# A change to a kernel

A Trainium2 kernel in raw Bass. Each change is traced through the code before it is run; then its result is given, and at the end why.

## The inputs

The reference program's inputs, by name, type and shape:

~~~text
x: float32 [4, 512, 256]
ctx_2048: float32 [4, 1601, 512]
mask_BxS2_if0: int32 [4, 1601]
L0_xattn_W_in: float32 [256, 256]
L0_xattn_b_in: float32 [256]
L0_xattn_g_res: float32 [256]
L0_xattn_g_init: float32 [512]
L0_ffn_gate_w: float32 [256, 8]
L0_ffn_w1: float32 [8, 256, 1024]
L0_ffn_w3: float32 [8, 256, 1024]
L0_ffn_w2: float32 [8, 1024, 256]
~~~

## The kernel

This version passes the check below. Parts that the changes do not touch are left out, as marked.

~~~python
import math
from contextlib import ExitStack
import numpy as np
import concourse.bass as bass
from concourse import mybir
P = 128
B, S, D = 4, 512, 256
S2, CD = 1601, 512
E, F = 8, 1024
T = B * S
TPB = S // P
PAIRS = TPB // 2
KD, KF = D // P, F // P
HALF = F // 2
EPS_LN, EPS_RMS, EPS_LOGP = 1e-5, 1e-5, 1e-3
BLOCKS = (2 * T + E * (P - 1) + E - 1) // P
assert BLOCKS == 39
STEP_PAIRS = BLOCKS // 2
TABLE = 1 + 2 * STEP_PAIRS + 3
PREV_BIT = 3
F_CHUNK, F_W2, F_W3, F_LOAD, F_RUN = (1 << n for n in range(6, 11))
CHUNK_BIT = 11
OUT_INIT = 32
CH = -(-S2 // P)
FULL = S2 // CH
RAW_SEM = 48
def build(nc, x, ctx, lens, w_in, b_in, g_res, g_init, gate_w, w1, w3, w2, out):
    f32, f32r, bf16 = mybir.dt.float32, mybir.dt.float32r, mybir.dt.bfloat16
    i32, u8, u32 = mybir.dt.int32, mybir.dt.uint8, mybir.dt.uint32
    ALU, ACT, AX = mybir.AluOpType, mybir.ActivationFunctionType, mybir.AxisListType
# ... lines 31 to 36 left out
    with stack:
        def sb(name, shape, dtype, on=stack):
            return on.enter_context(nc.sbuf_tensor(name, shape, dtype))
        def sem(name):
            return stack.enter_context(nc.semaphore(name))
        z_dram = nc.dram_tensor("z_rows", (T + P, D), f32, kind="Internal").ap()
        depool_dram = [nc.dram_tensor(f"depool_rows{b}", (S, D), f32, kind="Internal").ap() for b in range(B)]
# ... lines 44 to 57 left out
        UP = 2 * KD * F
        RAW = UP + KF * D
        raw = sb("raw", [P, 2, RAW], f32)
        raw_up = raw[:, :, 0:UP].rearrange("p s (m k f) -> p s m k f", m=2, k=KD)
        raw_dn = raw[:, :, UP:RAW].rearrange("p s (k d) -> p s k d", k=KF)
        raw_chunk = raw[:, :, :].rearrange("p s (m c) -> p (s m) c", m=3)
        with ExitStack() as early:
            batch = sb("batch", [P, 4, TPB, D], f32, early)
            hn, hnT, zT = batch[:, 0], [batch[:, 1], batch[:, 2]], batch[:, 3]
            N_LIST = 2 * B * TPB
            lists = batch[:, :, :, :].rearrange("p n j d -> p (n j d)").bitcast(bf16)
            hi_idx, hi_w = (lists[:, a:a + N_LIST * v * TABLE].rearrange("p (n v c) -> p n v c", v=v, c=TABLE)
                            for a, v in ((0, 2), (N_LIST * 2 * TABLE, 3)))
        hT = sb("hT", [P, 2, 2, KF, P], f32r)
# ... lines 72 to 87 left out
        split = sb("split", [P, 2, 2, RAW], f32r)
        up_hi, up_lo = (split[:, :, n, 0:UP].rearrange("p s (m k f) -> p s m k f", m=2, k=KD) for n in range(2))
        split_chunk = split[:, :, :, :].rearrange("p s n (m c) -> p (s n m) c", m=3)
        dn_hi, dn_lo = (split[:, :, n, UP:RAW].rearrange("p s (k d) -> p s k d", k=KF) for n in range(2))
# ... lines 92 to 127 left out
        NBC = B * CH
# ... lines 129 to 152 left out
        word = sb("word", [P, 1], f32)
# ... lines 154 to 164 left out
        bank = [stack.enter_context(nc.psum_tensor(f"bank{n}", [P, HALF], f32)) for n in range(8)]
# ... lines 166 to 172 left out
        p_idx = bank[7][:, 256:256 + 2 * TABLE]
        p_w = bank[5][:, 0:3 * TABLE]
        p_word = bank[4][0:1, 0:TABLE]
        p_win = bank[2]
# ... lines 177 to 180 left out
        names = """lens_in small_in consts keep_ready bytes_ready iota_ready wT_ready scan_ready prefix_ready
# ... lines 182 to 188 left out
            blocks_ready bf16_ready idx_ready z_rows tbl_step table_ready
            raw_first raw_ready hi_ready lo_first lo_ready x1_rows added_rows
            up0_done up1_done silu0_done silu1_done h0_done h1_done th0_done th1_done
            hT0hi_ready hT0lo_ready hT1hi_ready hT1lo_ready xT_done xThi_ready xTlo_ready
# ... lines 193 to 201 left out
        def pair(t, n):
            return t[:, 2 * n:2 * n + 2, :].rearrange("p j d -> p (j d)")
        def raw_load(eng, e, slot, signal, parts=(0, 1, 2)):
            for m in parts:
                to = raw_dn[:, ds(slot, 1)] if m == 2 else raw_up[:, ds(slot, 1), m]
                eng.dma_start(to, (w1, w3, w2)[m][ds(e, 1)].rearrange("o (k p) n -> p (o k) n", p=P))\
                   .then_inc(signal, 16)
        def step_word(eng, i):
            entry, top = table[0:1, ds(i, 1)], (3 << CHUNK_BIT) - 1
            if eng is nc.tensor:
                return eng.value_load(entry).with_bounds(min_val=0, max_val=top)
            return eng.value_load(entry, min_val=0, max_val=top)
        def expert(word):
            return word & (E - 1)
        def chunk_of(word):
            return (word >> CHUNK_BIT).with_bounds(min_val=0, max_val=2)
        def expert_before(word):
            return (word >> PREV_BIT) & (E - 1)
        def settle(eng):
            eng.sem_inc(s[f"settled_{'pool' if eng is nc.gpsimd else 'sp'}"], 1)
        def over_steps(eng, body):
            body(0, 0, 0, step_word(eng, 0))
            with eng.Fori(0, STEP_PAIRS) as pair:
                word = step_word(eng, pair * 2 + 1)
                with eng.If(word & F_RUN):
                    body(pair * 2 + 1, 1, pair, word)
                    word = step_word(eng, pair * 2 + 2)
                    with eng.If(word & F_RUN):
                        body(pair * 2 + 2, 0, pair + 1, word)
        def block_count(eng):
            eng.wait_ge(s["blocks_ready"], 1)
            return eng.value_load(blocks_i[:, :], min_val=E, max_val=BLOCKS)
        def at_end(eng, blocks, drain):
            with eng.If(blocks & 1):
                drain(blocks - 1, 0)
            with eng.If((blocks + 1) & 1):
                drain(blocks - 1, 1)
        def split_hi(act, raw3, m):
            act.activation(split_chunk[:, ds(raw3 * 2 + m, 1)], raw_chunk[:, ds(raw3 + m, 1)], ACT.Copy)\
               .then_inc(s["hi_ready"], 1)
        def split_lo(dve, e, raw3, m, signal="lo_ready"):
            dve.wait_ge(s["hi_ready"], e * 3 + m + 1)
            dve.tensor_tensor(split_chunk[:, ds(raw3 * 2 + m + 3, 1)], raw_chunk[:, ds(raw3 + m, 1)],
                              split_chunk[:, ds(raw3 * 2 + m, 1)].bitcast(f32), ALU.subtract)\
               .then_inc(s[signal], 1)
        @block.sync
        def _(sp):
# ... lines 249 to 253 left out
            def load_ctx(b):
                sp.dma_start(ctx_sb[:, b % 2], ctx[b, 0:S, :].rearrange("(j p) d -> p j d", p=P))\
                  .then_inc(ctx_in[b], 16)
            def load_x(b):
                sp.dma_start(x_all[:, b * TPB:(b + 1) * TPB, :], x[b].rearrange("(j p) d -> p j d", p=P))\
                  .then_inc(x_in[b], 16)
# ... lines 260 to 274 left out
            for k in range(B + 2):
                if k >= 2:
                    b = k - 2
                    sp.wait_ge(s["x1_ready"], PAIRS * (b + 1))
                    sp.dma_start(out[b * S:(b + 1) * S, :].rearrange("(j p) d -> p j d", p=P),
                                 x_all[:, b * TPB:(b + 1) * TPB, :]).then_inc(s["x1_rows"], 16)
                if k + 2 < B:
                    sp.wait_ge(s["hp_ready"], TPB * (k + 1))
                    sp.wait_ge(s["sq_ready"], TPB * (k + 1))
                    load_ctx(k + 2)
                if k < B:
                    sp.wait_ge(s["dep_ready"], PAIRS * (k + 1))
                    sp.dma_start(depool_dram[k].rearrange("(j p) d -> p j d", p=P), dep)\
                      .then_inc(dep_rows[k], 16)
                if k >= 2:
                    sp.wait_ge(s["z_ready"], TPB * (b + 1))
                    sp.dma_start(z_dram[b * S:(b + 1) * S, :].rearrange("(j p) d -> p j d", p=P), z[:, b % 2])\
                      .then_inc(z_out[b], 16)
                for e, m in parts[max(k - 1, 0):k] if k < B + 1 else parts[k - 1:]:
                    raw_load(sp, e, e, s["raw_ready"] if e else s["raw_first"], (m,))
            sp.wait_ge(s["lo_first"], 3)
            sp.wait_ge(s["raw_ready"], RAW_SEM)
            sp.wait_ge(s["xT_done"], 1)
            raw_load(sp, 2, 0, s["raw_ready"])
            sp.wait_ge(s["table_ready"], 1)
            def step(i, q, half, word):
                with sp.If(word & F_LOAD):
                    e = expert(word).with_bounds(min_val=0, max_val=E - 4)
                    sp.wait_ge(s["lo_ready"], e * 3 + 6)
                    settle(sp)
                    sp.wait_ge(s["raw_ready"], RAW_SEM * (e + 2))
                    settle(sp)
                    raw_load(sp, e + 3, (e + 1) & 1, s["raw_ready"])
            over_steps(sp, step)
        @block.gpsimd
        def _(pool):
            pool.memset(ident[:, :], 0.0).then_inc(s["affine_step"], 1)
            pool.memset(tri[:, :], 1.0).then_inc(s["affine_step"], 1)
            pool.memset(decayT[:, :], 0.0).then_inc(s["affine_step"], 1)
            pool.iota(iota_i, pattern=[[1, P]], base=0, channel_multiplier=0).then_inc(s["affine_step"], 1)
            pool.iota(ids_i, pattern=[[P, T // P + 1]], base=1, channel_multiplier=1)\
                .then_inc(s["affine_step"], 1)
            pool.memset(neg_half[:, :], -0.5).then_inc(s["affine_step"], 1)
            pool.wait_ge(s["affine_step"], 6)
            pool.affine_select(out=ident[:, :], in_=ident[:, :], compare_op=ALU.not_equal, fill=1.0,
                               base=0, pattern=[[-1, P]], channel_multiplier=1).then_inc(s["consts"], 1)
            pool.affine_select(out=tri[:, :], in_=tri[:, :], compare_op=ALU.is_gt, fill=0.0,
                               base=0, pattern=[[1, P]], channel_multiplier=-1).then_inc(s["consts"], 1)
            for k, v in enumerate(decay):
                if k:
                    pool.wait_ge(s["affine_step"], 6 + k)
                pool.affine_select(out=decayT[:, :], in_=decayT[:, :], compare_op=ALU.not_equal, fill=v,
                                   base=-k, pattern=[[1, 2 * P]], channel_multiplier=-1)\
                    .then_inc(s["affine_step"], 1)
            def pad_out():
                pool.wait_ge(s["pad_ready"], 1)
                for n in range(2):
                    pool.dma_start(out[T + n * P // 2:T + (n + 1) * P // 2, :], zeros[0:P // 2, :])\
                        .then_inc(s["added_rows"], OUT_INIT // 2)
            def pow1(b):
                pool.wait_ge(s["vin_ready"], 2 * (b + 1))
                pool.tensor_tensor(rs[:, b % 2], vin[:, :], neg_half[:, :], ALU.pow).then_inc(s["rs_ready"], 1)
            def gather(b):
                pool.wait_ge(s["plug_ready"], 1)
                pool.wait_ge(dep_rows[b], 16)
                if b >= 2:
                    pool.wait_ge(s["xd_ready"], b - 1)
                for j in range(TPB):
                    n = b * TPB + j
                    pool.indirect_dma_start(dg[:, b % 2, j, :], None, depool_dram[b][:, :],
                                            bass.IndirectOffsetOnAxis(ap=plugi[:, n:n + 1], axis=0))\
                        .then_inc(dg_in[b], 16)
            def pow2(b):
                pool.wait_ge(s["vin2_ready"], b + 1)
                pool.tensor_tensor(rs2[:, :], vin2[:, :], neg_half[:, 0:TPB], ALU.pow)\
                    .then_inc(s["rs2_ready"], 1)
            for k in range(B + 2):
                if k < B:
                    pow1(k)
                if k == 0:
                    pad_out()
                if 1 <= k <= B:
                    gather(k - 1)
                if k >= 2:
                    pow2(k - 2)
            split_lo(pool, 0, 0, 0, "lo_first")
            split_lo(pool, 0, 0, 1, "lo_first")
            pool.wait_ge(s["hi_step"], 1)
            pool.wait_ge(s["bf16_ready"], 14)
            half = slice(0, B * TPB)
            pool.tensor_tensor(hi_idx[:, half, 1, :], hi_eq[:, half, :],
                               tiles_b[:, half].unsqueeze(2).broadcast_to([P, B * TPB, TABLE]), ALU.mult)\
                .then_inc(s["tile_step"], 1)
            split_lo(pool, 0, 0, 2, "lo_first")
            def block_rows(i, q):
                pool.wait_ge(s["gidx_ready"], i + 1)
                settle(pool)
                pool.indirect_dma_start(xblk[:, q, :], None, z_dram[:, :],
                                        bass.IndirectOffsetOnAxis(ap=gidx[:, q:q + 1], axis=0))\
                    .then_inc(blk_in[q], 16)
            def add_rows(i, q):
                pool.wait_ge(s["y_ready"], i + 2)
                pool.wait_ge(s["added_rows"], OUT_INIT + 16 * i)
                settle(pool)
                pool.indirect_dma_start(out[:, :], bass.IndirectOffsetOnAxis(ap=itok[:, q:q + 1], axis=0),
                                        yblk[:, q, :], None, compute_op=ALU.add).then_inc(s["added_rows"], 16)
            pool.wait_ge(s["z_rows"], 16)
            for b in range(B):
                pool.wait_ge(z_out[b], 16)
            pool.wait_ge(s["sq_ready"], B * TPB)
            block_rows(0, 0)
            block_rows(1, 1)
            blocks = block_count(pool)
            pool.wait_ge(s["table_ready"], 1)
            pool.wait_ge(s["xT_done"], 1)
            block_rows(2, 0)
            pool.wait_ge(s["x1_rows"], 16 * B)
            def step(i, q):
                pool.wait_ge(s["xT_done"], i + 2)
                block_rows(i + 3, 1 - q)
                if not isinstance(i, int):
                    add_rows(i - 1, 1 - q)
            step(0, 0)
            with pool.Fori(0, STEP_PAIRS) as pair:
                with pool.If(step_word(pool, pair * 2 + 1) & F_RUN):
                    step(pair * 2 + 1, 1)
                    with pool.If(step_word(pool, pair * 2 + 2) & F_RUN):
                        step(pair * 2 + 2, 0)
            at_end(pool, blocks, add_rows)
            pool.wait_ge(s["added_rows"], OUT_INIT + blocks * 16)
            settle(pool)
            for q in range(2):
                pool.wait_ge(blk_in[q], ((blocks + 4 - q) >> 1) * 16)
                settle(pool)
        @block.scalar
        def _(act):
            def squares(b):
                act.wait_ge(ctx_in[b], 16)
                for j in range(TPB):
                    n = b * TPB + j
                    if n >= 2:
                        act.wait_ge(s["sq_ready"], n - 1)
                    act.activation(xblk[:, n % 2, :].bitcast(bf16), ctx_sb[:, b % 2, j, :], ACT.Square,
                                   accum_out=sumsq[:, b % 2, j:j + 1]).then_inc(s["sq_ready"], 1)
            def norm_first(b):
                act.wait_ge(s["nb1_ready"], b + 1)
                for j in range(TPB):
                    if b >= 1:
                        act.wait_ge(s["tn_ready"], TPB * b)
                    act.activation(hn[:, j, :], x_all[:, b * TPB + j, :], ACT.Identity,
                                   scale=rs[:, b % 2, TPB + j:TPB + j + 1], bias=nb1[:, j:j + 1])\
                       .then_inc(s["hn_ready"], 1)
            def transposed_first(b):
                if b >= 2:
                    act.wait_ge(s["hmm_ready"], TPB * (b - 1))
                for n in range(PAIRS):
                    act.wait_ge(s["tn_ready"], b * TPB + 2 * n + 2)
                    act.activation(pair(hnT[b % 2], n), pT[n][:, :], ACT.Copy)\
                       .then_inc(s["hnT_ready"], 1)
            def norm_second(b):
                act.wait_ge(s["nb2_ready"], b + 1)
                if b >= 2:
                    act.wait_ge(z_out[b - 2], 16)
                    act.wait_ge(s["tz_ready"], TPB * (b - 1))
                for j in range(TPB):
                    act.activation(z[:, b % 2, j, :], x_all[:, b * TPB + j, :], ACT.Identity,
                                   scale=rs2[:, j:j + 1], bias=nb2[:, j:j + 1]).then_inc(s["z_ready"], 1)
            def transposed_second(b):
                if b >= 1:
                    act.wait_ge(s["logit_mm"], b)
                for n in range(PAIRS):
                    act.wait_ge(s["tz_ready"], b * TPB + 2 * n + 2)
                    act.activation(pair(zT, n), pT[n][:, :], ACT.Copy)\
                       .then_inc(s["zT_ready"], 1)
            def exp_gap(b):
                act.wait_ge(s["gap_ready"], b + 1)
                act.activation(egap[:, :], gap[:, :], ACT.Exp).then_inc(s["egap_ready"], 1)
            squares(0)
            for k in range(B + 3):
# ... lines 454 to 478 left out
            def xT(i, q):
                act.wait_ge(s["xT_done"], i + 1)
                act.activation(xT_hi[:, q], p_xT, ACT.Copy).then_inc(s["xThi_ready"], 1)
            def hT(i, q, half):
                act.wait_ge(s[f"th{half}_done"], i + 1)
                act.activation(hT_hi[:, q, half * KF // 2:(half + 1) * KF // 2], p_hT[half][:, :], ACT.Copy)\
                   .then_inc(s[f"hT{half}hi_ready"], 1)
            def silu(i, half):
                act.wait_ge(s[f"up{half}_done"], i + 1)
                act.activation(gact[:, half * HALF:(half + 1) * HALF], p_gate[half][:, :], ACT.Silu)\
                   .then_inc(s[f"silu{half}_done"], 1)
            def y(i, q):
                act.wait_ge(s["y_done"], i + 1)
                act.wait_ge(s["added_rows"], OUT_INIT + 16 * (i - 1))
                act.wait_ge(s["meta_ready"], i + 1)
                act.activation(yblk[:, q, :], p_y, ACT.Copy, scale=wtok[:, q:q + 1]).then_inc(s["y_ready"], 1)
            def step(i, q, half, word):
                later = not isinstance(i, int) or i > 0
                silu(i, 0)
                if later:
                    hT(i - 1, 1 - q, 1)
                xT(i + 1, 1 - q)
                silu(i, 1)
                hT(i, q, 0)
                with act.If(word & F_CHUNK):
                    e = expert(word)
                    act.wait_ge(s["raw_ready"], RAW_SEM * (e + 1))
                    raw3 = ((e + 1) & 1) * 3
                    split_hi(act, raw3, chunk_of(word))
                    with act.If(word & F_W2):
                        with act.If(word & F_W3):
                            split_hi(act, raw3, 1)
                        if later:
                            act.wait_ge(s["y_done"], i)
                        split_hi(act, raw3, 2)
                if later:
                    y(i - 1, 1 - q)
            def drain(i, q):
                hT(i, q, 1)
                y(i, q)
            act.sem_inc(s["y_ready"], 1)
            blocks = block_count(act)
            xT(0, 0)
# ... lines 522 to 524 left out
        def _(dve):
# ... lines 526 to 601 left out
            def position(b):
                if b >= 2:
                    dve.wait_ge(s["count_ready"], b - 1)
                dve.tensor_tensor(onehot_lo[:, b % 2], iota_f[:, :].unsqueeze(1).broadcast_to([P, CH, P]),
                                  low[:, b * CH:(b + 1) * CH].unsqueeze(2).broadcast_to([P, CH, P]),
                                  ALU.is_equal).then_inc(s["onehot_ready"], 1)
            def plugs():
                dve.wait_ge(s["count_ready"], B)
                dve.tensor_scalar(bmask[:, :, :].rearrange("p b j -> p (b j)"), p_count, 0.5, None, ALU.is_gt)\
                   .then_inc(s["bmask_ready"], 1)
            def plugs_end():
                dve.wait_ge(s["plugmm_ready"], 1)
                dve.tensor_scalar(plugf[:, :, :].rearrange("p b j -> p (b j)"), p_plug, -1.0, 0.0, ALU.add, ALU.max)\
                   .then_inc(s["bmask_ready"], 1)
                dve.wait_ge(s["bmask_ready"], 2)
                dve.tensor_scalar(plugi[:, :], plugf[:, :, :].rearrange("p b j -> p (b j)"), float(S2 - 1), None,
                                  ALU.min).then_inc(s["plug_ready"], 1)
# ... lines 619 to 647 left out
            def depooled(b):
                if b >= 1:
                    dve.wait_ge(dep_rows[b - 1], 16)
                for n in range(PAIRS):
                    dve.wait_ge(s["depmm_ready"], b * TPB + 2 * n + 2)
                    dve.tensor_tensor(dep[:, 2 * n:2 * n + 2, :], pD[n][:, :].rearrange("p (j d) -> p j d", d=D),
                                      bin_[:, :].unsqueeze(1).broadcast_to([P, 2, D]), ALU.add)\
                       .then_inc(s["dep_ready"], 1)
# ... lines 656 to 676 left out
            def norm_second(b):
                dve.wait_ge(s["rs2_ready"], b + 1)
                dve.scalar_tensor_tensor(nb2[:, :], mv2[:, :, 0], -1.0, rs2[:, :], ALU.mult, ALU.mult)\
                   .then_inc(s["nb2_ready"], 1)
            def route(b):
# ... lines 682 to 687 left out
                for j in range(TPB):
                    dve.max_index(topi[:, j, :], top[:, j, :], logits[:, j, :]).then_inc(s["topi_ready"], 1)
                dve.tensor_tensor(gap[:, :], top[:, :, 1], top[:, :, 0], ALU.subtract).then_inc(s["gap_ready"], 1)
                dve.wait_ge(s["topi_ready"], TPB * (b + 1))
                if b >= 1:
                    dve.wait_ge(s["oh_ready"], b)
                dve.tensor_copy(topf[:, :, :], topi[:, :, 0:2].rearrange("p j r -> p r j")).then_inc(s["topf_ready"], 1)
                dve.wait_ge(s["topf_ready"], b + 1)
                tiles = slice(b * TPB, (b + 1) * TPB)
                dve.tensor_tensor(oh[:, :, tiles, :], iota_f[:, 0:E].unsqueeze(1).unsqueeze(1)
                                  .broadcast_to([P, 2, TPB, E]),
# ... lines 699 to 703 left out
            def places(b):
                tiles = slice(b * TPB, (b + 1) * TPB)
                dve.wait_ge(s["egap_ready"], b + 1)
                dve.tensor_scalar(den[:, :], egap[:, :], 1.0, None, ALU.add).then_inc(s["den_ready"], 1)
# ... lines 708 to 733 left out
            def place_rows(b):
                tiles = slice(b * TPB, (b + 1) * TPB)
                dve.wait_ge(s["rank_ready"], 4 * (b + 1))
                for r in range(2):
                    dve.tensor_tensor(lo_hot[:, r * B * TPB + b * TPB:r * B * TPB + (b + 1) * TPB, :],
                                      iota_f[:, :].unsqueeze(1).broadcast_to([P, TPB, P]),
                                      rank_lo[:, r, tiles].unsqueeze(2).broadcast_to([P, TPB, P]),
                                      ALU.is_equal).then_inc(s["lohot_ready"], 1)
            def scale_win():
                dve.wait_ge(s["small_in"], 16 * 5)
                dve.wait_ge(s["wT_ready"], 1)
                for k in range(KD):
                    dve.tensor_scalar(win[:, k, :], p_win[:, k * D:(k + 1) * D], gres[:, k:k + 1], None, ALU.mult)\
                       .then_inc(s["gw_ready"], 1)
# ... lines 748 to 789 left out
            def tbl(ins):
                count[0] += 1
                ins.then_inc(s["tbl_step"], 1)
                dve.wait_ge(s["tbl_step"], count[0])
# ... lines 794 to 798 left out
            tbl(dve.tensor_tensor_scan(cum[:, :], ones[:, 0:E], nblk[:, :], 0.0, ALU.mult, ALU.add))
            tbl(dve.tensor_tensor(start[:, :], cum[:, :], nblk[:, :], ALU.subtract))
            dve.wait_ge(s["count_ready"], B)
            tbl(dve.tensor_tensor(startm, oh[:, :, :, :].rearrange("p r j e -> p (r j) e"),
# ... lines 803 to 808 left out
            dve.wait_ge(s["ids_ready"], 1)
            halves = [slice(r * B * TPB, (r + 1) * B * TPB) for r in range(2)]
            full3 = [P, B * TPB, TABLE]
            for r, half in enumerate(halves):
# ... lines 813 to 824 left out
            for n in range(3):
# ... lines 826 to 828 left out
                if n < 2:
                    dve.wait_ge(s["part_step"], 2 * n + 1)
                    dve.tensor_tensor(rests[n + 1], rests[n], w_parts[:, n, :], ALU.subtract)\
                       .then_inc(s["part_step"], 1)
            dve.wait_ge(s["list_mm"], 1)
            dve.tensor_copy(number[:, :], p_idx[:, 0:TABLE]).then_inc(s["idx_step"], 1)
            dve.wait_ge(s["idx_step"], 1)
            dve.scalar_tensor_tensor(number[:, :], p_idx[:, TABLE:2 * TABLE], float(P), number[:, :],
                                     ALU.mult, ALU.add).then_inc(s["idx_step"], 1)
            dve.wait_ge(s["idx_step"], 2)
            dve.scalar_tensor_tensor(unused[:, :], number[:, :], 0.0, ids_f[:, B * TPB:B * TPB + 1]
                                     .broadcast_to([P, TABLE]), ALU.is_equal, ALU.mult).then_inc(s["idx_step"], 1)
            dve.wait_ge(s["idx_step"], 3)
            dve.scalar_tensor_tensor(idx_all[:, :], number[:, :], -1.0, unused[:, :], ALU.add, ALU.add)\
               .then_inc(s["idx_ready"], 1)
            dve.wait_ge(s["idx_ready"], 1)
            dve.tensor_copy(gidx[:, :], idx_all[:, 0:2]).then_inc(s["gidx_ready"], 2)
            dve.tensor_copy(blocks_i[:, :], cum[0:1, E - 1:E]).then_inc(s["blocks_ready"], 1)
            at = ids_f[:, 0:1]
            done, last_, done_blocks, done_before = (stepm[:, n, :] for n in range(4))
            dve.tensor_scalar(done, cum[:, :], at, None, ALU.is_lt).then_inc(s["fields_ready"], 1)
            dve.tensor_scalar(last_, cum[:, :], at, None, ALU.is_equal).then_inc(s["fields_ready"], 1)
            dve.scalar_tensor_tensor(done_blocks, cum[:, :], at, nblk[:, :], ALU.is_lt, ALU.mult)\
               .then_inc(s["fields_ready"], 1)
            dve.tensor_scalar(done_before, cum[:, :], -1.0, at, ALU.subtract, ALU.is_lt)\
               .then_inc(s["fields_ready"], 1)
            dve.wait_ge(s["fields_ready"], 4)
            dve.tensor_reduce(steps[:, :], stepm[:, :, :], AX.X, ALU.add).then_inc(s["fields_ready"], 1)
            dve.wait_ge(s["fields_ready"], 5)
            e_, last_, before_, e_before = (steps[:, n:n + 1] for n in range(4))
            j_, low6, low4, two_ = (low[:, n:n + 1] for n in range(4))
            f_e, f_before, f_chunk, f_w2, f_w3, f_load, f_run, f_m = (fields[:, n:n + 1] for n in range(8))
            dve.scalar_tensor_tensor(j_, at, 1.0, before_, ALU.subtract, ALU.subtract).then_inc(s["fields_ready"], 1)
            dve.tensor_scalar(f_e, e_, float(E - 1), None, ALU.min).then_inc(s["fields_ready"], 1)
            dve.tensor_scalar(f_before, e_before, float(E - 1), None, ALU.min).then_inc(s["fields_ready"], 1)
            dve.tensor_scalar(low6, e_, float(E - 2), None, ALU.is_le).then_inc(s["fields_ready"], 1)
            dve.tensor_scalar(low4, e_, float(E - 4), None, ALU.is_le).then_inc(s["fields_ready"], 1)
            dve.tensor_scalar(f_run, cum[:, E - 1:E], at, None, ALU.is_ge).then_inc(s["fields_ready"], 1)
            dve.wait_ge(s["fields_ready"], 11)
            dve.scalar_tensor_tensor(f_w2, j_, 1.0, last_, ALU.is_le, ALU.mult).then_inc(s["fields_ready"], 1)
            dve.scalar_tensor_tensor(f_w3, j_, 0.0, last_, ALU.is_equal, ALU.mult).then_inc(s["fields_ready"], 1)
            dve.scalar_tensor_tensor(f_chunk, j_, 2.0, low6, ALU.is_le, ALU.mult).then_inc(s["fields_ready"], 1)
            dve.tensor_scalar(f_m, j_, 2.0, None, ALU.min).then_inc(s["fields_ready"], 1)
            dve.wait_ge(s["fields_ready"], 15)
            dve.scalar_tensor_tensor(two_, j_, 2.0, f_w2, ALU.is_equal, ALU.add).then_inc(s["fields_ready"], 1)
            dve.wait_ge(s["fields_ready"], 16)
            dve.tensor_tensor(f_load, two_, low4, ALU.mult).then_inc(s["fields_ready"], 1)
            dve.wait_ge(s["fields_ready"], 17)
            dve.tensor_tensor(fields[:, :], fields[:, :], weights[:, :], ALU.mult).then_inc(s["fields_ready"], 1)
            dve.wait_ge(s["fields_ready"], 18)
            dve.tensor_reduce(word[:, :], fields[:, :], AX.X, ALU.add).then_inc(s["word_ready"], 1)
            dve.wait_ge(s["word_mm"], 1)
            dve.tensor_copy(table[:, :], p_word).then_inc(s["table_ready"], 1)
            def weight_rows(r):
                dve.wait_ge(s["part_step"], 5)
                for n in range(3):
                    dve.tensor_tensor(hi_w[:, halves[r], n, :], hi_eq[:, halves[r], :],
                                      w_parts[:, n, halves[r]].unsqueeze(2).broadcast_to(full3), ALU.mult)\
                       .then_inc(s["hi_step"], 1)
            def weights_out():
                dve.wait_ge(s["list_mm"], 2)
                dve.tensor_copy(w_all[:, :], p_w[:, 2 * TABLE:3 * TABLE]).then_inc(s["idx_ready"], 1)
                for n in (1, 0):
                    dve.wait_ge(s["idx_ready"], 3 - n)
                    dve.tensor_tensor(w_all[:, :], w_all[:, :], p_w[:, n * TABLE:(n + 1) * TABLE], ALU.add)\
                       .then_inc(s["idx_ready"], 1)
            def xT(i, q):
                dve.wait_ge(s["xThi_ready"], i + 1)
                dve.tensor_tensor(xT_lo[:, q].rearrange("p k t -> p (k t)"), p_xT,
                                  xT_hi[:, q].bitcast(f32).rearrange("p k t -> p (k t)"), ALU.subtract)\
                   .then_inc(s["xTlo_ready"], 1)
            def h(i, part):
                cols = slice(part * HALF, (part + 1) * HALF)
                dve.wait_ge(s[f"silu{part}_done"], i + 1)
                if not isinstance(i, int) or i > 0:
                    dve.wait_ge(s[f"th{part}_done"], i)
                dve.tensor_tensor(hmul[:, cols], gact[:, cols], p_lin[part][:, :], ALU.mult)\
                   .then_inc(s[f"h{part}_done"], 1)
            def hT(i, q, part):
                ks = slice(part * KF // 2, (part + 1) * KF // 2)
                dve.wait_ge(s[f"hT{part}hi_ready"], i + 1)
                dve.tensor_tensor(hT_lo[:, q, ks].rearrange("p k t -> p (k t)"), p_hT[part][:, :],
                                  hT_hi[:, q, ks].bitcast(f32).rearrange("p k t -> p (k t)"), ALU.subtract)\
                   .then_inc(s[f"hT{part}lo_ready"], 1)
            def next_index(i, q, half):
                dve.wait_ge(blk_in[q], 16 * half)
                dve.tensor_copy(gidx[:, q:q + 1], idx_all[:, ds(i, 1)]).then_inc(s["gidx_ready"], 1)
            def meta(i, q):
                dve.wait_ge(s["idx_ready"], 4)
                dve.wait_ge(s["added_rows"], OUT_INIT + 16 * (i - 1))
                dve.tensor_copy(wtok[:, q:q + 1], w_all[:, ds(i, 1)])
                dve.tensor_copy(itok[:, q:q + 1], idx_all[:, ds(i, 1)]).then_inc(s["meta_ready"], 1)
            def step(i, q, half, word):
                later = not isinstance(i, int) or i > 0
                h(i, 0)
                if later:
                    hT(i - 1, 1 - q, 1)
                    meta(i - 1, 1 - q)
                xT(i + 1, 1 - q)
                next_index(i + 3, 1 - q, half + q + 1)
                if not later:
                    weights_out()
                h(i, 1)
                hT(i, q, 0)
                with dve.If(word & F_CHUNK):
                    e = expert(word)
                    raw3 = ((e + 1) & 1) * 3
                    split_lo(dve, e + 1, raw3, chunk_of(word))
                    with dve.If(word & F_W2):
                        with dve.If(word & F_W3):
                            split_lo(dve, e + 1, raw3, 1)
                        split_lo(dve, e + 1, raw3, 2)
            dve.wait_ge(s["table_ready"], 1)
            dve.wait_ge(s["x1_rows"], 16 * B)
            for b in range(B):
                dve.wait_ge(z_out[b], 16)
            dve.wait_ge(s["lo_first"], 3)
            dve.sem_inc(s["lo_ready"], 3)
            xT(0, 0)
            next_index(2, 0, 1)
            weight_rows(0)
            weight_rows(1)
            def drain(i, q):
                hT(i, q, 1)
                meta(i, q)
            blocks = block_count(dve)
            over_steps(dve, step)
            at_end(dve, blocks, drain)
        @block.tensor
        def _(pe):
            def prefix():
                pe.wait_ge(s["consts"], 2)
                pe.wait_ge(s["scan_ready"], 1)
                pe.matmul(p_prefix, tri[:, :], ln_s[:, :, :, CH - 1].rearrange("p k b -> p (k b)"),
                          start=True, stop=True).then_inc(s["prefix_ready"], 1)
            def boundaries(b):
                pe.wait_ge(s["onehot_ready"], b + 2)
                for k in range(CH):
                    mm = pe.matmul(p_count[:, b * TPB:(b + 1) * TPB], onehot_lo[:, b % 2, k, :],
                                   onehot_hi[:, b * CH + k, :], start=(k == 0), stop=(k == CH - 1))
                mm.then_inc(s["count_ready"], 1)
            def plugs():
                pe.wait_ge(s["bmask_ready"], 1)
                pe.wait_ge(s["bf16_ready"], 12)
                flat = bmask[:, :, :].rearrange("p b j -> p (b j)")
                pe.matmul(p_plug, tri_b[:, :], flat, start=True, stop=False)
                pe.matmul(p_plug, ident_b[:, :], flat, start=False, stop=False)
                for j in range(TPB - 1):
                    more = TPB - 1 - j
                    mm = pe.matmul(p_plug.rearrange("p (b j) -> p b j", j=TPB)[:, :, j + 1:TPB], ones_b[:, :],
                                   bmask[:, :, j:j + 1].broadcast_to([P, B, more]),
                                   start=False, stop=(j == TPB - 2))
                mm.then_inc(s["plugmm_ready"], 1)
            def transposes(src, j, signal):
                for k in range(KD):
                    mm = pe.transpose(pT[j // 2][:, (j % 2) * D + k * P:(j % 2) * D + (k + 1) * P],
                                      src[:, j, k * P:(k + 1) * P], ident[:, :])
                mm.then_inc(signal, 1)
            def first(b):
                if b == 0:
                    pe.wait_ge(s["affine_step"], 6 + len(decay))
                if b >= 1:
                    pe.wait_ge(s["dep_ready"], PAIRS * b)
                for j in range(TPB):
                    pe.wait_ge(s["hp_ready"], b * TPB + j + 1)
                    acc = pD[j // 2][:, (j % 2) * D:(j % 2 + 1) * D]
                    mm = pe.matmul(acc, decayT[:, 0:P], hp[:, j, :], start=True, stop=(j == 0))
                    if j:
                        mm = pe.matmul(acc, decayT[:, P:2 * P], hp[:, j - 1, :], start=False, stop=True)
                    mm.then_inc(s["depmm_ready"], 1)
                if 1 <= b <= 2:
                    pe.wait_ge(s["hnT_ready"], PAIRS * b)
                elif b > 2:
                    pe.wait_ge(s["zT_ready"], PAIRS * (b - 2))
                for j in range(TPB):
                    pe.wait_ge(s["hn_ready"], b * TPB + j + 1)
                    transposes(hn, j, s["tn_ready"])
            def through_win(b):
                if b == 0:
                    pe.wait_ge(s["gw_ready"], KD)
                else:
                    pe.wait_ge(s["x1_ready"], PAIRS * b)
                for j in range(TPB):
                    pe.wait_ge(s["hnT_ready"], b * PAIRS + j // 2 + 1)
                    for k in range(KD):
                        mm = pe.matmul(pH[j // 2][:, (j % 2) * D:(j % 2 + 1) * D],
                                       hnT[b % 2][:, j, k * P:(k + 1) * P], win[:, k, :],
                                       start=(k == 0), stop=(k == KD - 1))
                    mm.then_inc(s["hmm_ready"], 1)
            def router(b):
                pe.wait_ge(s["hnT_ready"], PAIRS * min(b + 3, B))
                if b >= 1:
                    pe.wait_ge(s["zT_ready"], PAIRS * b)
                for j in range(TPB):
                    pe.wait_ge(s["z_ready"], b * TPB + j + 1)
                    transposes(z[:, b % 2], j, s["tz_ready"])
            def logits_of(b):
                if b >= 1:
                    pe.wait_ge(s["base_step"], 1 + b)
                for j in range(TPB):
                    pe.wait_ge(s["zT_ready"], b * PAIRS + j // 2 + 1)
                    for k in range(KD):
                        mm = pe.matmul(p_logit[:, j * E:(j + 1) * E], zT[:, j, k * P:(k + 1) * P], gate[:, k, :],
                                       start=(k == 0), stop=(k == KD - 1))
                mm.then_inc(s["logit_mm"], 1)
            def ranks(b):
                pe.wait_ge(s["picked_ready"], b + 1)
                pe.matmul(p_rank, tri_b[:, :], picked[:, :, :].rearrange("p j e -> p (j e)"), start=True, stop=False)
                for j in range(TPB - 1):
                    more = TPB - 1 - j
                    pe.matmul(p_rank.rearrange("p (j e) -> p j e", e=E)[:, j + 1:TPB, :], ones_b[:, :],
                              picked[:, j:j + 1, :].broadcast_to([P, more, E]), start=False, stop=(j == TPB - 2))
                for j in range(TPB):
                    mm = pe.matmul(p_total, ones_b[:, :], picked[:, j, :], start=(j == 0), stop=(j == TPB - 1))
                mm.then_inc(s["rank_mm"], 1)
            def lists(acc, rows, steps):
                for r in range(2):
                    pe.wait_ge(s["hi_step"], steps[r])
                    for n in range(r * B * TPB, (r + 1) * B * TPB):
                        mm = pe.matmul(acc, lo_hot[:, n, :], rows[:, n].rearrange("p v c -> p (v c)"),
                                       start=(n == 0), stop=(n == N_LIST - 1))
                mm.then_inc(s["list_mm"], 1)
            prefix()
            pe.wait_ge(s["small_in"], 16 * 5)
            for k in range(KD):
                for m in range(KD):
                    mm = pe.transpose(p_win[:, k * D + m * P:k * D + (m + 1) * P], win[:, m, k * P:(k + 1) * P],
                                      ident[:, :])
            mm.then_inc(s["wT_ready"], 1)
            boundaries(0)
            first(0)
            for b in range(1, B):
                boundaries(b)
            plugs()
            first(1)
            through_win(0)
            for k in range(2, B + 3):
                if k < B:
                    first(k)
                if k == B + 1:
                    router(k - 2)
                if k == B:
                    through_win(k - 1)
                if k >= 3:
                    ranks(k - 3)
                if k < B:
                    through_win(k - 1)
                if k < B + 1:
                    router(k - 2)
                if k < B + 2:
                    logits_of(k - 2)
            pe.wait_ge(s["lohot_ready"], 2 * B)
            pe.wait_ge(s["tile_step"], 1)
            lists(p_idx, hi_idx, (2, 5))
            pe.wait_ge(s["word_ready"], 1)
            pe.matmul(p_word, word[:, :], ident[:, 0:TABLE], start=True, stop=True).then_inc(s["word_mm"], 1)
            def three(acc, x_hi, x_lo, w_hi, w_lo, start, stop):
                for n, (xp, wp) in enumerate(((x_hi, w_hi), (x_hi, w_lo), (x_lo, w_hi))):
                    for out_, w_ in zip(acc, wp):
                        mm = pe.matmul(out_, xp, w_, start=start and n == 0, stop=stop and n == 2)
                return mm
            def xT(i, q, half):
                pe.wait_ge(blk_in[q], 16 * (half + 1))
                for k in range(KD):
                    mm = pe.transpose(p_xT[:, k * P:(k + 1) * P], xblk[:, q, k * P:(k + 1) * P], ident[:, :])
                mm.then_inc(s["xT_done"], 1)
            def up(slot, q, part):
                def weights(t, k):
                    return [t[:, ds(slot, 1), m, k, part * HALF:(part + 1) * HALF].rearrange("p o f -> p (o f)")
                            for m in range(2)]
                for k in range(KD):
                    mm = three((p_gate[part][:, :], p_lin[part][:, :]), xT_hi[:, q, k, :], xT_lo[:, q, k, :],
                               weights(up_hi, k), weights(up_lo, k), k == 0, k == KD - 1)
                mm.then_inc(s[f"up{part}_done"], 1)
            def hT(i, part):
                pe.wait_ge(s[f"h{part}_done"], i + 1)
                for k in range(KF // 2):
                    f0 = (part * KF // 2 + k) * P
                    mm = pe.transpose(p_hT[part][:, k * P:(k + 1) * P], hmul[:, f0:f0 + P], ident[:, :])
                mm.then_inc(s[f"th{part}_done"], 1)
            def down(i, q, e, slot, by_halves=False):
                if by_halves:
                    pe.wait_ge(s["hT0lo_ready"], i + 1)
                    pe.wait_ge(s["y_ready"], i + 1)
                else:
                    pe.wait_ge(s["hT1lo_ready"], i + 1)
                pe.wait_ge(s["lo_ready"], e * 3 + 3)
                for k in range(KF):
                    if by_halves and k == KF // 2:
                        pe.wait_ge(s["hT1lo_ready"], i + 1)
                    w_hi, w_lo = ([t[:, ds(slot, 1), k, :].rearrange("p o d -> p (o d)")] for t in (dn_hi, dn_lo))
                    mm = three((p_y,), hT_hi[:, q, k, :], hT_lo[:, q, k, :], w_hi, w_lo, k == 0, k == KF - 1)
                mm.then_inc(s["y_done"], 1)
            def step(i, q, half, word):
                later = not isinstance(i, int) or i > 0
                slot = word & 1
                pe.wait_ge(s["xTlo_ready"], i + 1)
                pe.wait_ge(s["lo_ready"], expert(word) * 3 + 2)
                up(slot, q, 0)
                if not later:
                    lists(p_w, hi_w, (8, 11))
                if later:
                    hT(i - 1, 1)
                xT(i + 1, 1 - q, half + q)
                up(slot, q, 1)
                hT(i, 0)
                if later:
                    down(i - 1, 1 - q, expert_before(word), (word >> PREV_BIT) & 1)
            def drain(i, q):
                hT(i, 1)
                down(i, q, E - 1, (E - 1) & 1, by_halves=True)
            pe.wait_ge(s["table_ready"], 1)
            blocks = block_count(pe)
            xT(0, 0, 0)
            over_steps(pe, step)
            at_end(pe, blocks, drain)
_INS = ["x", "ctx_2048", "mask_BxS2_if0", "L0_xattn_W_in", "L0_xattn_b_in", "L0_xattn_g_res", "L0_xattn_g_init",
        "L0_ffn_gate_w", "L0_ffn_w1", "L0_ffn_w3", "L0_ffn_w2"]
def kernel(**inputs):
    import numpy as _np
    import concourse.bacc as _bacc
    from concourse import mybir as _mybir
    from concourse.bass_utils import run_bass_kernel_spmd as _run
    nc = _bacc.Bacc("TRN2", target_bir_lowering=False, num_devices=1)
    arrays, args = {}, []
    for name in _INS:
        a = _np.ascontiguousarray(inputs[name])
        arrays[f"in_{name}"] = a
        args.append(nc.dram_tensor(f"in_{name}", a.shape, _mybir.dt.from_np(a.dtype), kind="ExternalInput").ap())
    args.append(nc.dram_tensor("out_0", (T + P, D), _mybir.dt.float32, kind="ExternalOutput").ap())
    build(nc, *args)
    r = _run(nc, [arrays], core_ids=[0])
    return r.results[0]["out_0"][0:T].reshape(B, S, D)
~~~

## The check

Each version is built for the chip and then run in the instruction-level simulator with its race detector on. The run must end, and the outputs must be finite and agree with the reference within bounds. A version can fail by a data race, a semaphore race, a deadlock, NaN or inf, wrong values, a read of memory that it has not written, or a refusal by the build. The simulator fills memory that was never written with NaN and refuses most reads of bytes that still belong to an earlier tile. The race detector takes semaphore waits and drains, with what follows from them, as order. Queue order serves between TensorE's matmuls and transposes, except in the row-tile case below; on another engine it does not order a compute instruction's write after an earlier compute instruction's read, whatever the distance. It also counts as data races, when nothing orders them, two engines on one PSUM bank and 32-partition quadrant, reads included; two matmuls from different row tiles of one tiling mode into one bank and quadrant; and two Pool instructions in which different Q7 cores both read or both write the same 16 partitions, the cores being counted from each operand's start partition. A wait on an engine's compute instruction covers its earlier compute instructions. Most reads of SBUF or PSUM bytes last written under another tensor's name are refused, padding included.

## Change 1, to the kernel above

~~~diff
--- before.py
+++ after.py
@@ -357,15 +357,12 @@
                     gather(k - 1)
                 if k >= 2:
                     pow2(k - 2)
-            split_lo(pool, 0, 0, 0, "lo_first")
-            split_lo(pool, 0, 0, 1, "lo_first")
             pool.wait_ge(s["hi_step"], 1)
             pool.wait_ge(s["bf16_ready"], 14)
             half = slice(0, B * TPB)
             pool.tensor_tensor(hi_idx[:, half, 1, :], hi_eq[:, half, :],
                                tiles_b[:, half].unsqueeze(2).broadcast_to([P, B * TPB, TABLE]), ALU.mult)\
                 .then_inc(s["tile_step"], 1)
-            split_lo(pool, 0, 0, 2, "lo_first")
             def block_rows(i, q):
                 pool.wait_ge(s["gidx_ready"], i + 1)
                 settle(pool)
@@ -918,18 +915,30 @@
                 dve.wait_ge(s["added_rows"], OUT_INIT + 16 * (i - 1))
                 dve.tensor_copy(wtok[:, q:q + 1], w_all[:, ds(i, 1)])
                 dve.tensor_copy(itok[:, q:q + 1], idx_all[:, ds(i, 1)]).then_inc(s["meta_ready"], 1)
+            def first_up(part):
+                cols = slice(part * HALF, (part + 1) * HALF)
+                dve.wait_ge(s["hi_ready"], 2)
+                dve.tensor_tensor(up_lo[:, 0, :, :, cols], raw_up[:, 0, :, :, cols],
+                                  up_hi[:, 0, :, :, cols].bitcast(f32), ALU.subtract)\
+                   .then_inc(s["lo_first"], 1)
             def step(i, q, half, word):
                 later = not isinstance(i, int) or i > 0
                 h(i, 0)
                 if later:
                     hT(i - 1, 1 - q, 1)
                     meta(i - 1, 1 - q)
+                else:
+                    weight_rows(0)
                 xT(i + 1, 1 - q)
                 next_index(i + 3, 1 - q, half + q + 1)
-                if not later:
-                    weights_out()
                 h(i, 1)
                 hT(i, q, 0)
+                if not later:
+                    weight_rows(1)
+                    split_lo(dve, 0, 0, 2, "lo_first")
+                    weights_out()
+                    dve.wait_ge(s["lo_first"], 3)
+                    dve.sem_inc(s["lo_ready"], 3)
                 with dve.If(word & F_CHUNK):
                     e = expert(word)
                     raw3 = ((e + 1) & 1) * 3
@@ -942,12 +951,10 @@
             dve.wait_ge(s["x1_rows"], 16 * B)
             for b in range(B):
                 dve.wait_ge(z_out[b], 16)
-            dve.wait_ge(s["lo_first"], 3)
-            dve.sem_inc(s["lo_ready"], 3)
+            first_up(0)
             xT(0, 0)
             next_index(2, 0, 1)
-            weight_rows(0)
-            weight_rows(1)
+            first_up(1)
             def drain(i, q):
                 hT(i, q, 1)
                 meta(i, q)
@@ -1123,15 +1130,20 @@
                 later = not isinstance(i, int) or i > 0
                 slot = word & 1
                 pe.wait_ge(s["xTlo_ready"], i + 1)
-                pe.wait_ge(s["lo_ready"], expert(word) * 3 + 2)
+                if later:
+                    pe.wait_ge(s["lo_ready"], expert(word) * 3 + 2)
+                else:
+                    pe.wait_ge(s["lo_first"], 1)
                 up(slot, q, 0)
-                if not later:
-                    lists(p_w, hi_w, (8, 11))
                 if later:
                     hT(i - 1, 1)
                 xT(i + 1, 1 - q, half + q)
+                if not later:
+                    pe.wait_ge(s["lo_first"], 2)
                 up(slot, q, 1)
                 hT(i, 0)
+                if not later:
+                    lists(p_w, hi_w, (8, 11))
                 if later:
                     down(i - 1, 1 - q, expert_before(word), (word >> PREV_BIT) & 1)
             def drain(i, q):
~~~

### Trace

1. The diff, in order.
- Pool: drops `split_lo` of expert 0 for m = 0, 1, 2 (three `lo_first` increments); keeps the `hi_idx` product and `tile_step`.
- DVE: new `first_up(part)` on `up_lo`, `raw_up`, `up_hi`, slot 0, columns of one half, one `lo_first` each.
- DVE `step`, first trip only: `weight_rows(0)` after `h(0,0)`; after `hT(0,0,0)` come `weight_rows(1)`, `split_lo` m = 2, `weights_out`, the `lo_first` wait and `lo_ready` += 3.
- DVE prologue: `first_up(0)`, `xT`, `next_index`, `first_up(1)`; the weight rows and the `lo_ready` seed leave.
- PE `step`, first trip: waits on `lo_first` 1 and 2 around the two `up` calls; `lists(p_w, hi_w, (8, 11))` moves after `hT(0, 0)`.

2. Is the `lo_first` count sound? The increments are now 1 (`first_up(0)`), 2 (`first_up(1)`) and 3 (`split_lo` m = 2), all from DVE in issue order. PE waits for 1 and 2, SP and DVE for 3. No Pool increment remains, so no two engines can meet one of these waits. Closed.

3. Do the operands of `first_up` match? `up_lo[:, 0, :, :, cols]` is [P, 2, 2, 512], as are `raw_up` and `up_hi`. They are SBUF fp32 or f32r operands, legal on DVE. The wait `hi_ready >= 2` covers m = 0 and 1, which are `w1` and `w3`, the whole UP range. `hi_ready >= 3` covers m = 2 through `split_lo`. The ACT splits of expert 0 are in left-out lines. Loading of raw slot 0 for expert 2 still waits for `lo_first` 3, so the raw reads finish first. Closed.

4. Does the first trip deadlock? PE: `up` part 0 needs `xTlo_ready` 1 and `lo_first` 1, both from the DVE prologue. `xT(1, 1, 0)` needs `blk_in[1]` 16. `up` part 1 needs `lo_first` 2, also prologue. `hT(0, 0)` needs `h0_done` 1, which DVE gives first in its step. `lists` needs `hi_step` 8 and 11. DVE reaches `weight_rows(1)` after `silu1_done` and `hT0hi_ready`, which need only `up1_done` and `th0_done`; PE signals both before `lists`. `weights_out` then needs `list_mm` 2, given by `lists`. SP's later raw load is not needed by that trip. No cycle.

5. Who owns the bytes of `hi_w`? `batch` is [P, 4, 4, 256] fp32 = 16384 bytes per partition, entered on `early`. The `with ExitStack() as early:` block ends before `hT = sb("hT", [P, 2, 2, KF, P], f32r)`, whose size is 2·2·8·128·4 = 16384 bytes. The space of `batch` is released at that exit and `hT`, the next tensor of exactly the same size, takes it. `hi_idx` and `hi_w` remain live views of `batch`.

6. Byte ranges of the views. N_LIST = 32 and TABLE = 42. `hi_idx` takes 32·2·42 = 2688 bf16, bytes 0 to 5376. `hi_w` takes 32·3·42 = 4032 bf16, bytes 5376 to 13440. Each n covers 252 bytes. Rows r = 0 (n 0..15) are 5376 to 9408; rows r = 1 are 9408 to 13440.

7. Where does `hT_lo[:, 0, 0:4]` lie? The definitions of `hT_hi` and `hT_lo` are left out, so both axis orders are tried. One q and one part has 8 chunks of 512 bytes = 4096. With part outermost, `hT_lo` starts at 8192 and its first half is 8192 to 10240. With q outermost it starts at 4096 and the half is 4096 to 6144. The first overlaps n 11..15 of r = 0 and part of r = 1; the second overlaps n 0..3 of r = 0. Both strike `hi_w[:, halves[0]]`.

8. How did the old order protect this? PE ran `lists(p_w, hi_w, ...)` before `hT(0, 0)`. DVE's `hT_lo` write waits for `hT0hi_ready`, ACT's increment waits for `th0_done`, and PE's transposes carrying `th0_done` follow the list matmuls. The Trainium skill states that TensorE matmuls start and complete in program order, so that chain ordered the reads before the write.

9. Does the new order keep the chain? PE now issues the transposes with `th0_done`, then `lists`. Its r = 0 matmuls wait only for `hi_step` 8, reached by `weight_rows(0)` before `xT(1, 1)` on DVE. Meanwhile `th0_done` = 1 releases ACT, `hT0hi_ready` = 1 releases DVE, and DVE writes `hT_lo[:, 0, 0:4]`. Nothing on DVE before that write waits for `list_mm` 2; that wait is in `weights_out`, later. Nothing on PE before the r = 0 matmuls waits for `hT0lo_ready`. The read and write of the same bytes are unordered. If DVE wins, PE also reads bytes last written as `hT`.

10. Second damage on the same bytes: with part outermost, `weight_rows(1)` writes 9408 to 13440 after the `hT_lo` half at 8192 to 10240, so 832 bytes of that half are lost before `down(0)` reads them. With q outermost this does not happen.

11. PSUM bank 5. `weights_out` reads `p_w` last with n = 0, raising `idx_ready` to 4, and no wait on 4 precedes `dve.sem_inc(s["lo_ready"], 3)`. In trip 1 PE's `hT(0, 1)` waits for `h1_done` 1, now issued before `weights_out`. `lo_ready` is raised by a sequencer increment; the Trainium skill warns that such an increment is no completion signal. If `p_hT[1]` is bank 5, this is a second unordered pair. The bank map is left out, so it stays open. If bank 5 is `p_y`, `hT1lo_ready` in `down` closes it.

12. The middle and last trips use unchanged code: `lo_ready` starts at 3 and climbs with the chunk splits. PE's trip 1 wait for at least 2 is met after the seed.

13. Weighing. Counts, shapes and progress hold. The moved `lists` breaks step 8's chain between its `hi_w` reads and the first `hT_lo` write, for either axis order, and step 9 finds no other in the new order. A race should be reported in trip 0; a refused read of foreign bytes could come first only if DVE outruns PE and that check speaks before the race detector. Bank 5 is a later, possible race of the same class.

Verdict before the run: it fails with a data race (chance of passing: 4 in 100).

### Result

The version failed with a data race.

~~~text
RaceCondition: Single-core race (core 0)
WRITE(hT) without proper synchronization with prior op READ(batch) which is PE instruction #327, but this WRITE is only synchronized with PE instructions through #315.
Prior Instruction I-2936 :  PE Matmult out=[dt.float32@bank5_set:[[512, 128], [1, 126]]] in=[dt.bfloat16@batch_set+4074:[[8192, 128], [1, 126]], dt.bfloat16@ctx_sb_set+1408:[[8192, 128], [1, 128]]] start_tensor_calc=False stop_tensor_calc=False tile_size=(128, 128) tile_position=(0, 0) 
Current Instruction I-1824 : DVE TensorTensor wait:S[hT0hi_ready]>=1 out=[dt.float32r@hT_set+2048:[[4096, 128], [1, 512]]] in=[dt.float32@bank4_set:[[512, 128], [1, 512]], dt.float32@hT_set:[[4096, 128], [1, 512]]] op=AluOpType.subtract  update:S[hT0lo_ready]++1
~~~

## Trying a fix

Step 9 found it: I-2936, a PE list matmul reading `batch_set+4074` (byte 8148, n = 11), is unordered with I-1824, the DVE write at `hT_set+2048` (byte 8192, step 7's part-outermost case). PE is covered only through #315, short of #327.

~~~diff
--- before.py
+++ after.py
@@ -933,9 +933,11 @@
                 next_index(i + 3, 1 - q, half + q + 1)
                 h(i, 1)
+                if not later:
+                    weight_rows(1)
                 hT(i, q, 0)
                 if not later:
-                    weight_rows(1)
                     split_lo(dve, 0, 0, 2, "lo_first")
                     weights_out()
+                    dve.wait_ge(s["idx_ready"], 4)
                     dve.wait_ge(s["lo_first"], 3)
                     dve.sem_inc(s["lo_ready"], 3)
@@ -1142,7 +1144,7 @@
                     pe.wait_ge(s["lo_first"], 2)
                 up(slot, q, 1)
-                hT(i, 0)
                 if not later:
                     lists(p_w, hi_w, (8, 11))
+                hT(i, 0)
                 if later:
                     down(i - 1, 1 - q, expert_before(word), (word >> PREV_BIT) & 1)
~~~

`th0_done` again follows `lists`. `weight_rows(1)` precedes DVE's `hT`, avoiding a deadlock on `hi_step` 11 and step 10's overwrite. The `idx_ready` 4 wait completes the `p_w` reads before `lo_ready` is seeded, closing step 11's possible bank 5 pair. `weights_out` supplies that count after `list_mm` 2, so no cycle appears. The remaining risk is a left-out overlay of `hi_eq` or `lo_hot` under tensors written before the later lists; passing is likely. Chance of passing: 84 in 100.

The patched version passed the check.

The run confirms that the patched version passes the check; it was not run on a chip. The patch cures the fault. It gives up the change's placing of `lists` and `weight_rows(1)` after the first `hT`; the rest of the change stays. The added `idx_ready` wait was not tested alone: it rests on the left-out bank map, and if `p_hT[1]` is not bank 5 it is more order than needed.

## Why change 1 failed

The deciding rule, from the check, is that a write needs a wait that covers another engine's earlier reads of its bytes. Before change 1, `lists` stood ahead of the transposes that raise `th0_done`, so the waits down to DVE's write covered it.

A chip would be harmed: `weight_rows(1)` overwrites part of the finished `hT_lo` half in DVE's own program order, and `down` reads it. The Trainium skill says engines synchronise only through semaphores.

The trace in hindsight. The verdict before the run was right, and so was its cause. Steps 8 and 9 decided it, on the byte ranges of steps 5 to 7, and they hold.

The failing run settles the axis order that step 7 left open: it is the part-outermost case. That also makes step 10's 832 bytes (10240 − 9408) real. The patched version lacks this second fault, since `weight_rows(1)` precedes DVE's first `hT`.

Step 11's bank 5 doubt stays open: the message shows bank 4 as `p_hT[0]`, but nothing printed shows `p_hT[1]`. The patched version waits for `idx_ready` 4 before it seeds `lo_ready`, so PE's next `hT` follows the `p_w` reads whichever bank it is. No run tested that doubt alone.

To carry over. When a matmul group moves past the transpose whose signal releases another engine's write, compute the byte range it reads and check whether that write, perhaps under a later tensor's name in freed space, still follows it through waits.
